# A change to a kernel

A Trainium2 kernel in raw Bass. Each change is traced through the code before it is run; then its result is given, and at the end why.

## The inputs

From the reference program:

~~~python
kernel_name = 'mk_dlrm_tower_d1_rec_r8_78c79f'
~~~

The reference program's inputs, by name, type and shape:

~~~text
dense_ctx: float32 [2048, 16]
ids: int32 [2048, 32]
tbl_0: float32 [1250, 64]
tbl_1: float32 [1250, 64]
tbl_2: float32 [125000, 64]
tbl_3: float32 [1250, 64]
tbl_4: float32 [1250, 64]
tbl_5: float32 [1250, 64]
tbl_6: float32 [1000, 64]
tbl_7: float32 [12500, 64]
tbl_8: float32 [1000, 64]
tbl_9: float32 [1000, 64]
tbl_10: float32 [1250, 64]
tbl_11: float32 [125000, 64]
tbl_12: float32 [125000, 64]
tbl_13: float32 [12500, 64]
tbl_14: float32 [12500, 64]
tbl_15: float32 [12500, 64]
tbl_16: float32 [12500, 64]
tbl_17: float32 [1000, 64]
tbl_18: float32 [1000, 64]
tbl_19: float32 [1250, 64]
tbl_20: float32 [1000, 64]
tbl_21: float32 [1250, 64]
tbl_22: float32 [1250, 64]
tbl_23: float32 [12500, 64]
tbl_24: float32 [1000, 64]
tbl_25: float32 [12500, 64]
tbl_26: float32 [1000, 64]
tbl_27: float32 [12500, 64]
tbl_28: float32 [1000, 64]
tbl_29: float32 [1000, 64]
tbl_30: float32 [1000, 64]
tbl_31: float32 [1000, 64]
W_top1: float32 [512, 512]
b_top1: float32 [512]
W_top2: float32 [512, 256]
b_top2: float32 [256]
W_top3: float32 [256, 1]
~~~

## The kernel

This version passes the check below. Parts that the changes do not touch are left out, as marked.

~~~python
from contextlib import ExitStack
import numpy as np
import concourse.bass as bass
from concourse import mybir
F32 = mybir.dt.float32
BF16 = mybir.dt.bfloat16
I32 = mybir.dt.int32
U32 = mybir.dt.uint32
ALU = mybir.AluOpType
ACT = mybir.ActivationFunctionType
AX = mybir.AxisListType
P = 128
BATCH = 2048
D = 64
TILES = BATCH // P
GROUPS = 4
GT = TILES // GROUPS
GB = GT * P
ROWS = [1250, 1250, 125000, 1250, 1250, 1250, 1000, 12500, 1000, 1000, 1250, 125000, 125000, 12500, 12500,
        12500, 12500, 1000, 1000, 1250, 1000, 1250, 1250, 12500, 1000, 12500, 1000, 12500, 1000, 1000, 1000, 1000]
FIELDS = len(ROWS)
SMALL = sorted((f for f in range(FIELDS) if ROWS[f] < 2000), key=lambda f: -ROWS[f])
MIDDLE = [f for f in range(FIELDS) if 2000 <= ROWS[f] < 20000]
LARGE = [f for f in range(FIELDS) if ROWS[f] >= 20000]
NSMALL, NBIG, NMID = len(SMALL), len(LARGE), len(MIDDLE)
NSTREAM = NSMALL + NMID
ORDER = SMALL + LARGE + MIDDLE
BIG0 = NSMALL
MID0 = NSMALL + NBIG
assert (NSMALL, NBIG, NMID) == (21, 3, 8)
HALF = P // 2
QA, QB = 20, 16
PACKS_A = -(-sum(ROWS[f] > HALF * QB for f in SMALL) // 2)
PACKS_B = -(-(NSMALL - 2 * PACKS_A) // 2)
PACKS = PACKS_A + PACKS_B
NA, NB = 2 * PACKS_A, NSMALL - 2 * PACKS_A
SROWS = PACKS_A * QA + PACKS_B * QB
CA_COLS = NA * QA
SCOLS = CA_COLS + NB * QB
SCOLS_PAD = 2 * SROWS
CHUNKS = 4
CROWS = SROWS // CHUNKS
QM = -(-12500 // P)
DH = D // 2
SLOT = QM * DH
NSLOT = 4
assert SROWS == 2 * QM and CROWS * D == SLOT and SLOT <= 2 * 2048
assert QA * HALF >= 1250 and QB * HALF >= 1000
Q = [QA] * NA + [QB] * NB + [QM] * NMID
FROWS = 3 * NSTREAM + 2
FPAD = 96
ONE = 3 * NSTREAM
assert FROWS <= FPAD
FEAT_BATCHES = [(0, GT), (GT, TILES - GT)]
FEAT_BANKS = [(0, 0, GT), (1, 0, GT), (0, GT, 6), (0, GT + 6, 6), (1, GT, 6), (1, GT + 6, 6)]
FEAT_NEEDS = [1, 2, 3, 3, 4, 4]
FEAT_BESIDE = {9: (2, 3), 12: (4, 5)}
DENSE = 16
H1, H2 = 512, 256
K1 = FIELDS * (FIELDS - 1) // 2 + DENSE
EARLY = K1 // 2
KE = EARLY // P
MT1, MT2 = H1 // P, H2 // P
MAGIC = 1.5 * 2.0 ** 23
def early_columns():
    c = [(i, 10 + j) for i in range(10) for j in range(10)]
    for a in (0, 10):
        c += [(a + i, a + 5 + j) for i in range(5) for j in range(5)]
    for d in range(1, 5):
        c += [(5 * b + i, 5 * b + i + d) for b in range(4) for i in range(5 - d)]
    c += [(i, 20) for i in range(20)]
    c += [(i, 21) for i in range(21)]
    return c + [(i, 22) for i in range(9)]
def late_columns():
    c = [(i, 22) for i in range(9, 22)] + [(i, 23) for i in range(23)]
    c += [(i, MID0 + m) for m in range(NMID - 1) for i in range(MID0)]
    c += [(24 + i, 27 + j) for i in range(3) for j in range(3)]
    for d in (1, 2):
        c += [(24 + 3 * b + i, 24 + 3 * b + i + d) for b in range(2) for i in range(3 - d)]
    c += [(i, 30) for i in range(24, 30)]
    return c + [(i, 31) for i in range(31)]
C_RECT, C_SQ, C_DIAG, C_20, C_21, C_22 = 16, 116, 166, 206, 226, 247
L_23, L_MID, L_RECT, L_DIAG, L_30, L_31 = 13, 36, 204, 213, 219, 225
assert len(early_columns()) + DENSE == EARLY and len(late_columns()) == K1 - EARLY
assert len(set(early_columns() + late_columns())) == K1 - DENSE
def pack_span(k):
    if k < PACKS_A:
        return 2 * QA * k, 2 * QA * (k + 1)
    a = CA_COLS + 2 * QB * (k - PACKS_A)
    return a, min(a + 2 * QB, SCOLS)
NI = PACKS + GT
SMALL_HOTS = GROUPS * NI
SMALL_PICKS = TILES
AHEAD = 36
def mid_hots(k):
    return SMALL_HOTS + 2 * GROUPS * k
def mid_picks(k):
    return SMALL_PICKS + GROUPS * k
def mid_hots_beside(g, m):
    return [(g, 2 * m), (g, 2 * m + 1)]
MID_PICKS = {(1, 3): 0, (2, 3): 1, (3, 3): 2}
PICKED_EARLY = len(MID_PICKS)
def l1_done(u):
    return MT1 * (u + 1) if u < GROUPS else MT1 * GROUPS + (MT1 + MT2) * (u - GROUPS) + MT1
def dlrm_tower(nc, dense, ids, qconst, hotc, maskc, small, mids, big, w1, b1, w2, b2, w3, out):
    ctx = ExitStack()
    with ctx:
        def sb(name, shape, dt):
            return ctx.enter_context(nc.sbuf_tensor(name, shape, dt))
        def ps(name, shape, dt=F32):
            return ctx.enter_context(nc.psum_tensor(name, shape, dt))
        def sem(name):
            return ctx.enter_context(nc.semaphore(name))
        slots = sb("slots", [P, NSLOT, SLOT], F32)
# ... lines 115 to 137 left out
        msums = sb("msums", [P, QM], F32)
        mparts = sb("mparts", [P, 2, 3, QM], BF16)
# ... lines 140 to 143 left out
        hots = [(area, area, lot, lot)[g][:, hot_at[g]:hot_at[g] + n_hot].bitcast(BF16).rearrange(
            "p (k b) -> p k b", k=PACKS) for g in range(GROUPS)]
        zE = area[:, 0:TILES * EARLY].rearrange("p (t k) -> p t k", t=TILES)
        zL = area[:, TILES * EARLY:TILES * EARLY + GT * EARLY].rearrange("p (t k) -> p t k", t=GT)
        rows = sb("rows", [P, NBIG, TILES, D], F32)
        hotm = sb("hotm", [P, 2, BATCH], BF16)
        masks = sb("masks", [P, 2, GT, SCOLS], BF16)
        maskm = sb("maskm", [P, 2, TILES, QM], BF16)
        prods = sb("prods", [P, TILES * QM], F32)
        prod = prods[:, 0:GT * SCOLS].rearrange("p (t c) -> p t c", t=GT)
        prodm = prods[:, :].rearrange("p (t q) -> p t q", t=TILES)
# ... lines 155 to 164 left out
        psL = ps("psL", [P, 2, 512])
# ... lines 166 to 171 left out
        d_dense = sem("d_dense")
        d_small = [sem(f"d_small{c}") for c in range(CHUNKS)]
        d_half = [sem(f"d_half{i}") for i in range(NSLOT)]
        d_sum = [sem(f"d_sum{i}") for i in range(NSLOT)]
        d_w1 = sem("d_w1")
        d_w2 = sem("d_w2")
        d_vec = sem("d_vec")
        d_big = [[sem(f"d_big{f}_{g}") for g in range(GROUPS)] for f in range(NBIG)]
# ... lines 180 to 186 left out
        dist_done = sem("dist_done")
        hot_done = sem("hot_done")
        small_summed = sem("small_summed")
        mid_summed = sem("mid_summed")
        parts_ready = sem("parts_ready")
        mparts_ready = sem("mparts_ready")
        picked = sem("picked")
        taken = sem("taken")
        zE_ready = sem("zE_ready")
        zL_body = sem("zL_body")
        zL_ready = sem("zL_ready")
# ... lines 198 to 205 left out
        y_copied = sem("y_copied")
        def z_bank(u, c):
            return psZ[:, 0, :] if u < GROUPS or c == 0 else psD[:, 0, :]
        block = ctx.enter_context(nc.Block())
        @block.sync
        def _(sp):
            sp.dma_start(ids_sb[:, :, :], ids).then_inc(d_ids, 16)
            sp.dma_start(q_sb[:, :, :], qconst).then_inc(d_q, 16)
            for c in range(CHUNKS):
                sp.dma_start(lot[:, c * SLOT:(c + 1) * SLOT],
                             small[:, c * SLOT:(c + 1) * SLOT]).then_inc(d_small[c], 16)
            for k in range(NMID):
                if k == NSLOT - 1:
                    sp.wait_ge(featT_done, len(FEAT_BANKS))
                if k >= NSLOT:
                    sp.wait_ge(mid_summed, k - NSLOT + 1)
                sp.dma_start(slots[:, k % NSLOT, :], mids[k][:, 0, :]).then_inc(d_half[k % NSLOT], 16)
                if k == 0:
                    sp.dma_start(dense_sb[:, :, :], dense).then_inc(d_dense, 16)
                    sp.dma_start(b1_sb[:, :], b1).then_inc(d_vec, 16)
                    sp.dma_start(b2_sb[:, :], b2).then_inc(d_vec, 16)
                    sp.dma_start(w3_sb[:, :], w3).then_inc(d_vec, 16)
                    sp.dma_start(w1_sb[:, :, :], w1).then_inc(d_w1, 16)
                if k == NSLOT:
                    sp.dma_start(w2_sb[:, :, :], w2).then_inc(d_w2, 16)
            sp.wait_ge(y_copied, 1)
            sp.dma_start(out, y_sb[:, :]).then_inc(d_out, 16)
            sp.wait_ge(d_out, 16)
        @block.gpsimd
        def _(pool):
            pool.memset(ident[:, :], 0.0).then_inc(ident_zero, 1)
            pool.memset(identb[:, :], 0.0).then_inc(ident_zero, 1)
            pool.wait_ge(ident_zero, 2)
            for m in (identb, ident):
                pool.affine_select(out=m[:, :], in_=m[:, :], compare_op=ALU.not_equal, fill=1.0, base=0,
                                   pattern=[[-1, P]], channel_multiplier=1).then_inc(ident_ready, 1)
            pool.wait_ge(d_ids, 16)
            def gather(f, t):
                pool.indirect_dma_start(
                    out=rows[:, f, t, :], out_offset=None, in_=big[f],
                    in_offset=bass.IndirectOffsetOnAxis(
                        ap=ids_sb[:, t, NSTREAM + f:NSTREAM + f + 1].bitcast(U32), axis=0),
                ).then_inc(d_big[f][t // GT], 16)
            def add_half_rows(k):
                i = k % NSLOT
                pool.wait_ge(d_half[i], 16 * (k // NSLOT + 1))
                pool.dma_start(slots[:, i, :], mids[k][:, 1, :], accum_op=ALU.add,
                               max_dma_last_dim=2 * SLOT).then_inc(d_sum[i], 16)
            for f in (0, 1):
                for t in range(TILES // 2):
                    gather(f, t)
            for t in range(TILES // 2, TILES // 2 + GT):
                gather(0, t)
            add_half_rows(0)
            add_half_rows(1)
            pool.wait_ge(picked, SMALL_PICKS)
            add_half_rows(2)
            for t in range(TILES // 2 + GT, TILES):
                gather(0, t)
            for t in range(TILES // 2, TILES):
                gather(1, t)
            add_half_rows(3)
            for t in range(TILES):
                gather(2, t)
                if t == 5:
                    add_half_rows(4)
                if t == 11:
                    add_half_rows(5)
            for k in range(6, NMID):
                add_half_rows(k)
        @block.scalar
        def _(act):
            n = 0
            act.dma_start(hotc_sb[:, :], hotc).then_inc(d_const, 16)
            act.dma_start(maskc_sb[:, :], maskc).then_inc(d_const, 16)
            def copy_feat(i):
                which, t0, nt = FEAT_BANKS[i]
                act.wait_ge(featT_done, i + 1)
                act.activation((featAT, featBT)[which][:, t0 * P:(t0 + nt) * P],
                               psH[0:FPAD, i % 2, :].bitcast(BF16)[:, 0:nt * P], ACT.Copy).then_inc(featT_copied, 1)
            def indicator(dst, cols, tiles=None):
                nonlocal n
                act.wait_ge(dist_done, n + 1)
                src = psD[:, n % 3, 0:cols]
                if tiles:
                    src = src.rearrange("p (t q) -> p t q", t=tiles)
                act.activation(dst, src, ACT.Relu, bias=1.0, scale=-1.0).then_inc(hot_done, 1)
                n += 1
            def small_hot(g, i):
                if g == 2 and i == 0:
                    act.wait_ge(small_summed, CHUNKS)
                if g >= 2 and i == PACKS:
                    act.wait_ge(taken, GT * (g - 1))
                if i < PACKS:
                    indicator(hots[g][:, i, :], GB)
                else:
                    indicator(masks[:, g % 2, i - PACKS, :], SCOLS)
            def mid_hot(k, i):
                if k >= 2 and i == 0:
                    act.wait_ge(taken, mid_picks(k - 1))
                if i < GROUPS:
                    indicator(hotm[:, k % 2, i * GB:(i + 1) * GB], GB)
                else:
                    indicator(maskm[:, k % 2, (i - GROUPS) * GT:(i - GROUPS + 1) * GT, :], GT * QM, GT)
            def copy_zT(u, c):
                if u >= 2:
                    act.wait_ge(h_done, l1_done(u - 2))
                act.wait_ge(zT_done, u * KE + c + 1)
                act.activation(zT[:, u % 2, c, :], z_bank(u, c), ACT.Copy).then_inc(zT_copied, 1)
            def early_part(u):
                for m in range(MT1):
                    for k, i in mid_hots_beside(u, m):
                        mid_hot(k, i)
                    act.wait_ge(h_done, MT1 * u + m + 1)
                    act.activation(h1part[:, u, m, :], psH[:, (MT1 * u + m) % 2, :], ACT.Identity,
                                   bias=b1_sb[:, m:m + 1]).then_inc(part_copied, 1)
                    if u + 1 < GROUPS and m >= MT1 - KE:
                        copy_zT(u + 1, m - (MT1 - KE))
# ... lines 324 to 333 left out
                copy_zT(0, c)
            for g in range(GROUPS):
                early_part(g)
            for k in range(GROUPS, NMID):
                for i in range(2 * GROUPS):
                    mid_hot(k, i)
            for c in range(KE):
# ... lines 341 to 358 left out
        def _(dve):
            v = nc.vector
            done = [0]
            def link(ins):
                done[0] += 1
                ins.then_inc(chain, 1)
                dve.wait_ge(chain, done[0])
            for ft in (featA, featB):
                v.memset(ft[:, :, ONE:FPAD], 1.0)
            link(v.memset(parts[:, :, :], 0.0))
            dve.wait_ge(d_ids, 16)
            dve.wait_ge(d_q, 16)
            def features(ft, t0, nt):
                x, x1, x2 = (ft[:, t0:t0 + nt, i * NSTREAM:(i + 1) * NSTREAM] for i in range(3))
                sq = tmp[2][:, t0:t0 + nt, :]
                link(v.tensor_tensor(sq, x, x, ALU.mult))
                link(v.tensor_copy(x1, sq))
                v.tensor_tensor(x2, sq, x1, ALU.subtract).then_inc(feat_ready, 1)
# ... lines 377 to 389 left out
            def halves(i, half):
                pp = slice(half * HALF, (half + 1) * HALF)
                na = 2 * QA * PACKS_A
                return (parts[pp, i, 0:na].rearrange("p (k h q) -> p k h q", h=2, q=QA)[:, :, half, :],
                        parts[pp, i, na:SCOLS_PAD].rearrange("p (k h q) -> p k h q", h=2, q=QB)[:, :, half, :])
            def small_rows(x, half):
                pp = slice(half * HALF, (half + 1) * HALF)
                na = QA * PACKS_A
                return (x[pp, 0:na].rearrange("p (k q) -> p k q", q=QA),
                        x[pp, na:SROWS].rearrange("p (k q) -> p k q", q=QB))
            def split_small():
                for i, src in ((0, sums), (1, rest)):
# ... lines 402 to 412 left out
                    else:
                        last.then_inc(parts_ready, 1)
            def small_take(g):
                dve.wait_ge(hot_done, NI * (g + 1))
                for t in range(GT):
                    n = g * GT + t
                    dve.wait_ge(picked, n + 1)
                    v.tensor_tensor(prod[:, t, :], psL[:, n % 2, 0:SCOLS], masks[:, g % 2, t, :],
                                    ALU.mult).then_inc(taken, 1)
                dve.wait_ge(taken, GT * (g + 1))
                tt = slice(g * GT, (g + 1) * GT)
                v.reduce_sum(s[:, tt, 0:NA], prod[:, :, 0:CA_COLS].rearrange("p t (f q) -> p t f q", q=QA),
                             axis=AX.X)
                link(v.reduce_sum(s[:, tt, NA:NSMALL],
                                  prod[:, :, CA_COLS:SCOLS].rearrange("p t (f q) -> p t f q", q=QB), axis=AX.X))
            def mid_sums(k):
                ms = msums[:, :]
                dve.wait_ge(d_sum[k % NSLOT], 16 * (k // NSLOT + 1))
                v.reduce_sum(ms, slots[:, k % NSLOT, :].rearrange("p (r d) -> p r d", d=DH),
                             axis=AX.X).then_inc(mid_summed, 1)
                dve.wait_ge(mid_summed, k + 1)
                if k >= 2:
                    dve.wait_ge(picked, mid_picks(k - 1))
                mrest = rest[:, 0:QM]
                link(v.tensor_copy(mparts[:, k % 2, 0, :], ms))
                link(v.tensor_tensor(mrest, ms, mparts[:, k % 2, 0, :], ALU.subtract))
                link(v.tensor_copy(mparts[:, k % 2, 1, :], mrest))
                v.tensor_tensor(mparts[:, k % 2, 2, :], mrest, mparts[:, k % 2, 1, :],
                                ALU.subtract).then_inc(mparts_ready, 1)
            def mid_product(k, g):
                n = mid_picks(k) + g
                tt = slice(g * GT, (g + 1) * GT)
                dve.wait_ge(picked, n + 1)
                v.tensor_tensor(prodm[:, tt, :], psL[:, n % 2, 0:GT * QM].rearrange("p (t q) -> p t q", t=GT),
                                maskm[:, k % 2, tt, :], ALU.mult).then_inc(taken, 1)
            def mid_take(k):
                dve.wait_ge(hot_done, mid_hots(k + 1))
                for g in range(GROUPS):
                    mid_product(k, g)
                dve.wait_ge(taken, mid_picks(k + 1))
                link(v.reduce_sum(s[:, :, MID0 + k:MID0 + k + 1], prodm, axis=AX.X))
            def last_take():
                k = NMID - 1
                dve.wait_ge(hot_done, mid_hots(k + 1))
                for g in range(GROUPS):
                    mid_product(k, g)
                    dve.wait_ge(taken, mid_picks(k) + g + 1)
                    tt = slice(g * GT, (g + 1) * GT)
                    link(v.reduce_sum(s[:, tt, FIELDS - 1:FIELDS], prodm[:, tt, :], axis=AX.X))
                    if g == 0:
                        late_last(0)
            def big_rows(f, g0, g1):
                for g in range(g0, g1):
                    dve.wait_ge(d_big[f][g], 16 * GT)
                tt = slice(g0 * GT, g1 * GT)
                link(v.reduce_sum(s[:, tt, BIG0 + f:BIG0 + f + 1], rows[:, f, tt, :], axis=AX.X))
            def outer(dst, tt, i0, ni, j0, nj):
                nt = tt.stop - tt.start
                return v.tensor_tensor(dst.rearrange("p t (i j) -> p t i j", j=nj),
                                       s[:, tt, i0:i0 + ni].unsqueeze(3).to_broadcast([P, nt, ni, nj]),
                                       s[:, tt, j0:j0 + nj].unsqueeze(2).to_broadcast([P, nt, ni, nj]), ALU.mult)
            def by_one(dst, tt, i0, ni, j):
                nt = tt.stop - tt.start
                return v.tensor_tensor(dst, s[:, tt, i0:i0 + ni],
                                       s[:, tt, j:j + 1].to_broadcast([P, nt, ni]), ALU.mult)
            def diagonal(dst, tt, i0, nb, b, d):
                x = s[:, tt, i0:i0 + nb * b].rearrange("p t (k i) -> p t k i", i=b)
                return v.tensor_tensor(dst.rearrange("p t (k i) -> p t k i", i=b - d),
                                       x[:, :, :, 0:b - d], x[:, :, :, d:b], ALU.mult)
            def early_small(tt):
                v.tensor_copy(zE[:, tt, 0:DENSE], dense_sb[:, tt, :])
                outer(zE[:, tt, C_RECT:C_SQ], tt, 0, 10, 10, 10)
                outer(zE[:, tt, C_SQ:C_SQ + 25], tt, 0, 5, 5, 5)
                outer(zE[:, tt, C_SQ + 25:C_DIAG], tt, 10, 5, 15, 5)
                c = C_DIAG
                for d in range(1, 5):
                    diagonal(zE[:, tt, c:c + 4 * (5 - d)], tt, 0, 4, 5, d)
                    c += 4 * (5 - d)
                by_one(zE[:, tt, C_20:C_21], tt, 0, 20, 20)
            def early_big(tt):
                by_one(zE[:, tt, C_21:C_22], tt, 0, 21, 21)
                by_one(zE[:, tt, C_22:EARLY], tt, 0, 9, 22).then_inc(zE_ready, 1)
            def late_body(g):
                tt = slice(g * GT, (g + 1) * GT)
                by_one(zL[:, :, 0:L_23], tt, 9, 13, 22)
                by_one(zL[:, :, L_23:L_MID], tt, 0, 23, 23)
                v.tensor_tensor(zL[:, :, L_MID:L_RECT].rearrange("p t (j i) -> p t j i", i=MID0),
                                s[:, tt, MID0:FIELDS - 1].unsqueeze(3).to_broadcast([P, GT, NMID - 1, MID0]),
                                s[:, tt, 0:MID0].unsqueeze(2).to_broadcast([P, GT, NMID - 1, MID0]), ALU.mult)
                outer(zL[:, :, L_RECT:L_DIAG], tt, 24, 3, 27, 3)
                diagonal(zL[:, :, L_DIAG:L_DIAG + 4], tt, 24, 2, 3, 1)
                diagonal(zL[:, :, L_DIAG + 4:L_30], tt, 24, 2, 3, 2)
                by_one(zL[:, :, L_30:L_31], tt, 24, 6, 30).then_inc(zL_body, 1)
            def late_last(g):
                tt = slice(g * GT, (g + 1) * GT)
                by_one(zL[:, :, L_31:EARLY], tt, 0, 31, 31).then_inc(zL_ready, 1)
            def late_z(g):
                dve.wait_ge(zT_done, KE * (GROUPS + g))
                late_body(g)
                late_last(g)
            def add_half(g, m):
                if g >= 2 and m == 0:
                    dve.wait_ge(h_done, l1_done(GROUPS + g - 2) + MT2)
                n = l1_done(GROUPS + g) - MT1 + m
                dve.wait_ge(h_done, n + 1)
                if g == 0 and m == 0:
                    dve.wait_ge(part_copied, MT1 * GROUPS)
                v.tensor_tensor(h1T[:, g % 2, m, :], psH[:, n % 2, :], h1part[:, g, m, :],
                                ALU.add).then_inc(h1_added, 1)
            first, second = slice(0, TILES // 2), slice(TILES // 2, TILES)
            for c in range(CHUNKS):
                dve.wait_ge(d_small[c], 16)
                rr = slice(c * CROWS, (c + 1) * CROWS)
                v.reduce_sum(sums[:, rr], small_sb[:, rr, :], axis=AX.X).then_inc(small_summed, 1)
            dve.wait_ge(small_summed, CHUNKS)
            split_small()
            small_take(0)
            small_take(1)
            dve.wait_ge(d_dense, 16)
            early_small(first)
            big_rows(0, 0, 2)
# ... lines 534 to 544 left out
            for k in range(2, NMID):
                mid_sums(k)
                mid_take(k - 1)
                if k == NMID - 2:
                    big_rows(2, 0, 4)
            late_body(0)
            last_take()
            for g in range(GROUPS):
                if 1 <= g < GROUPS - 2:
                    late_z(g + 1)
# ... lines 555 to 561 left out
        def _(pe):
            t_ = nc.tensor
            pe.wait_ge(ident_ready, 2)
            def feat_bank(i):
                which, t0, nt = FEAT_BANKS[i]
                pe.wait_ge(feat_ready, FEAT_NEEDS[i])
                if i >= 2:
                    pe.wait_ge(featT_copied, i - 1)
                o = psH[0:FPAD, i % 2, :].bitcast(BF16)
                for t in range(nt):
                    last = t_.transpose(o[:, t * P:(t + 1) * P], (featA, featB)[which][:, t0 + t, :], identb[:, :])
                last.then_inc(featT_done, 1)
            nd = 0
            def dist_bank():
                nonlocal nd
                if nd >= 3:
                    pe.wait_ge(hot_done, nd - 2)
                nd += 1
                return psD[:, (nd - 1) % 3, :]
            def small_dist(g, i):
                o = dist_bank()
                if i < PACKS:
                    t_.matmul(o, hotc_sb[:, i * P:(i + 1) * P], featAT[:, g * GB:(g + 1) * GB],
                              start=True, stop=True).then_inc(dist_done, 1)
                else:
                    c = (g * GT + i - PACKS) * P
                    t_.matmul(o[:, 0:SCOLS], featBT[:, c:c + P], maskc_sb[:, 0:SCOLS],
                              start=True, stop=True).then_inc(dist_done, 1)
            def mid_dist(k, i):
                o = dist_bank()
                if i < GROUPS:
                    t_.matmul(o, hotc_sb[:, (PACKS + k) * P:(PACKS + k + 1) * P],
                              featAT[:, i * GB:(i + 1) * GB], start=True, stop=True).then_inc(dist_done, 1)
                else:
                    for t in range(GT):
                        c = ((i - GROUPS) * GT + t) * P
                        last = t_.matmul(o[:, t * QM:(t + 1) * QM], featBT[:, c:c + P],
                                         maskc_sb[:, SCOLS + k * QM:SCOLS + (k + 1) * QM], start=True, stop=True)
                    last.then_inc(dist_done, 1)
            def small_pick(g, t):
                if t == 0:
                    pe.wait_ge(hot_done, NI * g + PACKS)
                n = g * GT + t
                if n >= 2:
                    pe.wait_ge(taken, n - 1)
                for k in range(PACKS):
                    c0, c1 = pack_span(k)
                    for i in range(3):
                        last = t_.matmul(psL[:, n % 2, c0:c1], hots[g][:, k, t * P:(t + 1) * P],
                                         parts[:, i, c0:c1], start=(i == 0), stop=(i == 2))
                last.then_inc(picked, 1)
            def mid_pick(k):
                pe.wait_ge(hot_done, mid_hots(k) + GROUPS)
                pe.wait_ge(mparts_ready, k + 1)
                for g in range(GROUPS):
                    n = mid_picks(k) + g
                    pe.wait_ge(taken, n - 1)
                    for t in range(GT):
                        c = (g * GT + t) * P
                        for i in range(3):
                            last = t_.matmul(psL[:, n % 2, t * QM:(t + 1) * QM], hotm[:, k % 2, c:c + P],
                                             mparts[:, k % 2, i, :], start=(i == 0), stop=(i == 2))
                    last.then_inc(picked, 1)
            def transposes(u, c):
                z = zE[:, u * GT:(u + 1) * GT, :] if u < GROUPS else zL
                if u < GROUPS and c == 0:
                    pe.wait_ge(zE_ready, u // 2 + 1)
                if u >= GROUPS:
                    pe.wait_ge(zL_body if c == 0 else zL_ready, u - GROUPS + 1)
                n = u * KE + c
                if u > GROUPS or (u == GROUPS and c == 0):
                    pe.wait_ge(zT_copied, n - 1 if u > GROUPS else n)
                elif u == GROUPS:
                    pe.wait_ge(hot_done, mid_hots(NMID))
                elif n >= 1:
                    pe.wait_ge(zT_copied, n)
                for t in range(GT):
                    last = t_.transpose(z_bank(u, c)[:, t * P:(t + 1) * P], z[:, t, c * P:(c + 1) * P], ident[:, :])
                last.then_inc(zT_done, 1)
            def h_bank_free(n):
                r = n - 2
                if r < 0:
                    return
                if r < MT1 * GROUPS:
                    pe.wait_ge(part_copied, r + 1)
                    return
                g, i = divmod(r - MT1 * GROUPS, MT1 + MT2)
                if i < MT1:
                    pe.wait_ge(h1_added, g * MT1 + i + 1)
                else:
                    pe.wait_ge(h2_ready, g * MT2 + i - MT1 + 1)
            def layer1(u, m):
                n = l1_done(u) - MT1 + m
                h_bank_free(n)
                k0 = 0 if u < GROUPS else KE
                for c in range(KE):
                    pe.wait_ge(zT_copied, u * KE + c + 1)
                    last = t_.matmul(psH[:, n % 2, :], w1_sb[:, k0 + c, m * P:(m + 1) * P], zT[:, u % 2, c, :],
                                     start=(c == 0), stop=(c == KE - 1))
                last.then_inc(h_done, 1)
            def layer2(g, m):
                n = l1_done(GROUPS + g) + m
                h_bank_free(n)
                for c in range(MT1):
                    pe.wait_ge(h1_ready, MT1 * g + c + 1)
                    last = t_.matmul(psH[:, n % 2, :], w2_sb[:, c, m * P:(m + 1) * P], h1T[:, g % 2, c, :],
                                     start=(c == 0), stop=(c == MT1 - 1))
                last.then_inc(h_done, 1)
            def layer3(g):
                if g == 0:
                    pe.wait_ge(taken, mid_picks(NMID))
                pe.wait_ge(h2_ready, MT2 * (g + 1))
                for t in range(GT):
                    for c in range(MT2):
                        last = t_.matmul(psY[:, g * GT + t:g * GT + t + 1], h2T[:, c, t * P:(t + 1) * P],
                                         w3_sb[:, c:c + 1], start=(c == 0), stop=(c == MT2 - 1))
                last.then_inc(y_done, 1)
            feat_bank(0)
            feat_bank(1)
            pe.wait_ge(d_const, 32)
            pe.wait_ge(featT_copied, 2)
            for i in range(NI):
                if i in FEAT_BESIDE:
                    for bank in FEAT_BESIDE[i]:
                        feat_bank(bank)
                small_dist(0, i)
            pe.wait_ge(featT_copied, len(FEAT_BANKS))
            for n_d in range(NI, AHEAD):
                small_dist(*divmod(n_d, NI))
            pe.wait_ge(parts_ready, 1)
            for n_p in range(2 * GT + 2):
                small_pick(*divmod(n_p, GT))
                for n_d in (AHEAD + 2 * n_p, AHEAD + 2 * n_p + 1):
                    small_dist(*divmod(n_d, NI))
            for n_d in range(AHEAD + 2 * (2 * GT + 2), SMALL_HOTS):
                small_dist(*divmod(n_d, NI))
            pe.wait_ge(d_w1, 16)
            for c in range(KE):
                transposes(0, c)
            for g in range(GROUPS):
                for m in range(MT1):
# ... lines 703 to 708 left out
                    if g == 0 and m == 2:
                        for t in range(GT):
                            small_pick(3, t)
                    if g + 1 < GROUPS and m >= MT1 - KE:
                        transposes(g + 1, m - (MT1 - KE))
                    if (g, m) in MID_PICKS:
                        mid_pick(MID_PICKS[g, m])
            for k in range(GROUPS, NMID):
                for i in range(2 * GROUPS):
                    mid_dist(k, i)
                    if i == GROUPS - 1:
                        mid_pick(k - 1)
            mid_pick(NMID - 1)
            pe.wait_ge(d_w2, 16)
            for c in range(KE):
                transposes(GROUPS, c)
# ... lines 725 to 765 left out
def kernel(**inputs):
# ... lines 767 to 769 left out
    from concourse.bass_utils import run_bass_kernel_spmd as _run
    def arr(name):
        return np.asarray(inputs[name])
    def padded(f, parts, q):
        t = arr(f"tbl_{f}")
        full = np.zeros((parts * q, D), t.dtype)
        full[:t.shape[0]] = t
        return full.reshape(parts, q * D)
# ... lines 778 to 785 left out
    rows = list(range(K1 - DENSE, K1))
    for i, j in early_columns() + late_columns():
        a, b = sorted((ORDER[i], ORDER[j]))
        rows.append(first[a] + b - a - 1)
    arrays = {
        "dense": arr("dense_ctx").reshape(P, TILES, DENSE),
        "ids": arr("ids")[:, SMALL + MIDDLE + LARGE].reshape(P, TILES, FIELDS),
        "qconst": qconst, "hotc": hotc, "maskc": maskc,
        "small": np.concatenate(small, axis=1),
    }
    for k in range(NMID):
        arrays[f"mid{k}"] = padded(MIDDLE[k], P, QM).reshape(P, QM, 2, DH).transpose(0, 2, 1, 3).reshape(P, 2, SLOT)
    for n, f in enumerate(LARGE):
        arrays[f"big{n}"] = arr(f"tbl_{f}")
    arrays["w1"] = arr("W_top1")[rows].reshape(K1 // P, P, H1).transpose(1, 0, 2)
    arrays["b1"] = arr("b_top1").reshape(MT1, P).T
    arrays["w2"] = arr("W_top2").reshape(MT1, P, H2).transpose(1, 0, 2)
    arrays["b2"] = arr("b_top2").reshape(MT2, P).T
    arrays["w3"] = arr("W_top3").reshape(MT2, P).T
    arrays = {k: np.ascontiguousarray(a) for k, a in arrays.items()}
    nc = _bacc.Bacc("TRN2", target_bir_lowering=False, num_devices=1)
    ap = {k: nc.dram_tensor(f"in_{k}", a.shape, _mybir.dt.from_np(a.dtype), kind="ExternalInput").ap()
          for k, a in arrays.items()}
    out = nc.dram_tensor("out_y", (P, TILES), _mybir.dt.float32, kind="ExternalOutput").ap()
# ... lines 810 to 815 left out
~~~

## The check

Each version is built for the chip and then run in the instruction-level simulator with its race detector on. The run must end, and the outputs must be finite and agree with the reference within bounds. A version can fail by a data race, a semaphore race, a deadlock, NaN or inf, wrong values, a read of memory that it has not written, or a refusal by the build. The simulator fills memory that was never written with NaN and refuses most reads of bytes that still belong to an earlier tile. The race detector takes semaphore waits and drains, with what follows from them, as order. Queue order serves between TensorE's matmuls and transposes, except in the row-tile case below; on another engine it does not order a compute instruction's write after an earlier compute instruction's read, whatever the distance. It also counts as data races, when nothing orders them, two engines on one PSUM bank and 32-partition quadrant, reads included; two matmuls from different row tiles of one tiling mode into one bank and quadrant; and two Pool instructions in which different Q7 cores both read or both write the same 16 partitions, the cores being counted from each operand's start partition. A wait on an engine's compute instruction covers its earlier compute instructions. Most reads of SBUF or PSUM bytes last written under another tensor's name are refused, padding included.

## Change 1, to the kernel above

~~~diff
--- before.py
+++ after.py
@@ -19,15 +19,19 @@
 ROWS = [1250, 1250, 125000, 1250, 1250, 1250, 1000, 12500, 1000, 1000, 1250, 125000, 125000, 12500, 12500,
         12500, 12500, 1000, 1000, 1250, 1000, 1250, 1250, 12500, 1000, 12500, 1000, 12500, 1000, 1000, 1000, 1000]
 FIELDS = len(ROWS)
+NMID = 5
+NFIRST = 2
 SMALL = sorted((f for f in range(FIELDS) if ROWS[f] < 2000), key=lambda f: -ROWS[f])
 MIDDLE = [f for f in range(FIELDS) if 2000 <= ROWS[f] < 20000]
 LARGE = [f for f in range(FIELDS) if ROWS[f] >= 20000]
-NSMALL, NBIG, NMID = len(SMALL), len(LARGE), len(MIDDLE)
+GATHERED = LARGE + MIDDLE[NMID:]
+NSMALL, NBIG = len(SMALL), len(GATHERED)
 NSTREAM = NSMALL + NMID
-ORDER = SMALL + LARGE + MIDDLE
+ORDER = SMALL + GATHERED[:NFIRST] + MIDDLE[:NMID] + GATHERED[NFIRST:]
 BIG0 = NSMALL
-MID0 = NSMALL + NBIG
-assert (NSMALL, NBIG, NMID) == (21, 3, 8)
+MID0 = NSMALL + NFIRST
+LAST0 = MID0 + NMID
+assert (NSMALL, NBIG, NMID, LAST0) == (21, 6, 5, 28)
 HALF = P // 2
 QA, QB = 20, 16
 PACKS_A = -(-sum(ROWS[f] > HALF * QB for f in SMALL) // 2)
@@ -41,10 +45,10 @@
 CHUNKS = 4
 CROWS = SROWS // CHUNKS
 QM = -(-12500 // P)
-DH = D // 2
-SLOT = QM * DH
+QH = QM // 2
+SLOT = QH * D
 NSLOT = 4
-assert SROWS == 2 * QM and CROWS * D == SLOT and SLOT <= 2 * 2048
+assert SROWS == 2 * QM and CROWS == QH and QM % 2 == 0
 assert QA * HALF >= 1250 and QB * HALF >= 1000
 Q = [QA] * NA + [QB] * NB + [QM] * NMID
 FROWS = 3 * NSTREAM + 2
@@ -72,15 +76,13 @@
     c += [(i, 21) for i in range(21)]
     return c + [(i, 22) for i in range(9)]
 def late_columns():
-    c = [(i, 22) for i in range(9, 22)] + [(i, 23) for i in range(23)]
-    c += [(i, MID0 + m) for m in range(NMID - 1) for i in range(MID0)]
-    c += [(24 + i, 27 + j) for i in range(3) for j in range(3)]
-    for d in (1, 2):
-        c += [(24 + 3 * b + i, 24 + 3 * b + i + d) for b in range(2) for i in range(3 - d)]
-    c += [(i, 30) for i in range(24, 30)]
-    return c + [(i, 31) for i in range(31)]
+    c = [(i, 22) for i in range(9, 22)]
+    c += [(i, MID0 + m) for m in range(NMID) for i in range(MID0)]
+    c += [(MID0 + i, MID0 + i + d) for d in range(1, NMID) for i in range(NMID - d)]
+    c += [(i, j) for j in range(LAST0, FIELDS) for i in range(LAST0)]
+    return c + [(LAST0 + i, LAST0 + i + d) for d in range(1, 4) for i in range(4 - d)]
 C_RECT, C_SQ, C_DIAG, C_20, C_21, C_22 = 16, 116, 166, 206, 226, 247
-L_23, L_MID, L_RECT, L_DIAG, L_30, L_31 = 13, 36, 204, 213, 219, 225
+L_MID, L_DIAG, L_LAST, L_TRI = 13, 128, 138, 250
 assert len(early_columns()) + DENSE == EARLY and len(late_columns()) == K1 - EARLY
 assert len(set(early_columns() + late_columns())) == K1 - DENSE
 def pack_span(k):
@@ -97,9 +99,9 @@
 def mid_picks(k):
     return SMALL_PICKS + GROUPS * k
 def mid_hots_beside(g, m):
-    return [(g, 2 * m), (g, 2 * m + 1)]
-MID_PICKS = {(1, 3): 0, (2, 3): 1, (3, 3): 2}
-PICKED_EARLY = len(MID_PICKS)
+    k = (0, 1, None, 2)[g]
+    return [] if k is None else [(k, 2 * m), (k, 2 * m + 1)]
+MID_PICKS = {(2, b): [(0, b)] for b in range(GROUPS)} | {(3, b): [(1, b)] for b in range(GROUPS)}
 def l1_done(u):
     return MT1 * (u + 1) if u < GROUPS else MT1 * GROUPS + (MT1 + MT2) * (u - GROUPS) + MT1
 def dlrm_tower(nc, dense, ids, qconst, hotc, maskc, small, mids, big, w1, b1, w2, b2, w3, out):
@@ -145,7 +147,11 @@
             "p (k b) -> p k b", k=PACKS) for g in range(GROUPS)]
         zE = area[:, 0:TILES * EARLY].rearrange("p (t k) -> p t k", t=TILES)
         zL = area[:, TILES * EARLY:TILES * EARLY + GT * EARLY].rearrange("p (t k) -> p t k", t=GT)
-        rows = sb("rows", [P, NBIG, TILES, D], F32)
+        rows_first = sb("rows_first", [P, NFIRST, TILES, D], F32)
+        n_last = (NBIG - NFIRST) * GT * D
+        rows_early = sb("rows_early", [P, 2 * n_last], F32)
+        rows_last = [(rows_early, slots[:, 2, :])[g // 2][:, g % 2 * n_last:(g % 2 + 1) * n_last].rearrange(
+            "p (f t d) -> p f t d", f=NBIG - NFIRST, t=GT) for g in range(GROUPS)]
         hotm = sb("hotm", [P, 2, BATCH], BF16)
         masks = sb("masks", [P, 2, GT, SCOLS], BF16)
         maskm = sb("maskm", [P, 2, TILES, QM], BF16)
@@ -172,7 +178,6 @@
         d_dense = sem("d_dense")
         d_small = [sem(f"d_small{c}") for c in range(CHUNKS)]
         d_half = [sem(f"d_half{i}") for i in range(NSLOT)]
-        d_sum = [sem(f"d_sum{i}") for i in range(NSLOT)]
         d_w1 = sem("d_w1")
         d_w2 = sem("d_w2")
         d_vec = sem("d_vec")
@@ -187,7 +192,7 @@
         dist_done = sem("dist_done")
         hot_done = sem("hot_done")
         small_summed = sem("small_summed")
-        mid_summed = sem("mid_summed")
+        half_summed = sem("half_summed")
         parts_ready = sem("parts_ready")
         mparts_ready = sem("mparts_ready")
         picked = sem("picked")
@@ -206,6 +211,9 @@
         y_copied = sem("y_copied")
         def z_bank(u, c):
             return psZ[:, 0, :] if u < GROUPS or c == 0 else psD[:, 0, :]
+        def half_rows(h):
+            return (msums[:, QH * (h % 2):QH * (h % 2 + 1)],
+                    slots[:, h % NSLOT, :].rearrange("p (r d) -> p r d", d=D))
         block = ctx.enter_context(nc.Block())
         @block.sync
         def _(sp):
@@ -214,19 +222,19 @@
             for c in range(CHUNKS):
                 sp.dma_start(lot[:, c * SLOT:(c + 1) * SLOT],
                              small[:, c * SLOT:(c + 1) * SLOT]).then_inc(d_small[c], 16)
-            for k in range(NMID):
-                if k == NSLOT - 1:
+            for h in range(2 * NMID):
+                if h == NSLOT - 1:
                     sp.wait_ge(featT_done, len(FEAT_BANKS))
-                if k >= NSLOT:
-                    sp.wait_ge(mid_summed, k - NSLOT + 1)
-                sp.dma_start(slots[:, k % NSLOT, :], mids[k][:, 0, :]).then_inc(d_half[k % NSLOT], 16)
-                if k == 0:
+                if h >= NSLOT:
+                    sp.wait_ge(half_summed, h - NSLOT + 1)
+                sp.dma_start(slots[:, h % NSLOT, :], mids[h // 2][:, h % 2, :]).then_inc(d_half[h % NSLOT], 16)
+                if h == 1:
                     sp.dma_start(dense_sb[:, :, :], dense).then_inc(d_dense, 16)
                     sp.dma_start(b1_sb[:, :], b1).then_inc(d_vec, 16)
                     sp.dma_start(b2_sb[:, :], b2).then_inc(d_vec, 16)
                     sp.dma_start(w3_sb[:, :], w3).then_inc(d_vec, 16)
                     sp.dma_start(w1_sb[:, :, :], w1).then_inc(d_w1, 16)
-                if k == NSLOT:
+                if h == 2 * NMID - 1:
                     sp.dma_start(w2_sb[:, :, :], w2).then_inc(d_w2, 16)
             sp.wait_ge(y_copied, 1)
             sp.dma_start(out, y_sb[:, :]).then_inc(d_out, 16)
@@ -242,37 +250,26 @@
             pool.wait_ge(d_ids, 16)
             def gather(f, t):
                 pool.indirect_dma_start(
-                    out=rows[:, f, t, :], out_offset=None, in_=big[f],
+                    out=rows_first[:, f, t, :] if f < NFIRST else rows_last[t // GT][:, f - NFIRST, t % GT, :],
+                    out_offset=None, in_=big[f],
                     in_offset=bass.IndirectOffsetOnAxis(
                         ap=ids_sb[:, t, NSTREAM + f:NSTREAM + f + 1].bitcast(U32), axis=0),
                 ).then_inc(d_big[f][t // GT], 16)
-            def add_half_rows(k):
-                i = k % NSLOT
-                pool.wait_ge(d_half[i], 16 * (k // NSLOT + 1))
-                pool.dma_start(slots[:, i, :], mids[k][:, 1, :], accum_op=ALU.add,
-                               max_dma_last_dim=2 * SLOT).then_inc(d_sum[i], 16)
             for f in (0, 1):
                 for t in range(TILES // 2):
                     gather(f, t)
             for t in range(TILES // 2, TILES // 2 + GT):
                 gather(0, t)
-            add_half_rows(0)
-            add_half_rows(1)
-            pool.wait_ge(picked, SMALL_PICKS)
-            add_half_rows(2)
             for t in range(TILES // 2 + GT, TILES):
                 gather(0, t)
             for t in range(TILES // 2, TILES):
                 gather(1, t)
-            add_half_rows(3)
-            for t in range(TILES):
-                gather(2, t)
-                if t == 5:
-                    add_half_rows(4)
-                if t == 11:
-                    add_half_rows(5)
-            for k in range(6, NMID):
-                add_half_rows(k)
+            for g in range(GROUPS):
+                if g == 2:
+                    pool.wait_ge(half_summed, 2 * NMID - 3)
+                for f in range(NFIRST, NBIG):
+                    for t in range(g * GT, (g + 1) * GT):
+                        gather(f, t)
         @block.scalar
         def _(act):
             n = 0
@@ -334,7 +331,7 @@
                 copy_zT(0, c)
             for g in range(GROUPS):
                 early_part(g)
-            for k in range(GROUPS, NMID):
+            for k in range(3, NMID):
                 for i in range(2 * GROUPS):
                     mid_hot(k, i)
             for c in range(KE):
@@ -427,10 +424,11 @@
                                   prod[:, :, CA_COLS:SCOLS].rearrange("p t (f q) -> p t f q", q=QB), axis=AX.X))
             def mid_sums(k):
                 ms = msums[:, :]
-                dve.wait_ge(d_sum[k % NSLOT], 16 * (k // NSLOT + 1))
-                v.reduce_sum(ms, slots[:, k % NSLOT, :].rearrange("p (r d) -> p r d", d=DH),
-                             axis=AX.X).then_inc(mid_summed, 1)
-                dve.wait_ge(mid_summed, k + 1)
+                for h in (2 * k, 2 * k + 1):
+                    dve.wait_ge(d_half[h % NSLOT], 16 * (h // NSLOT + 1))
+                    dst, src = half_rows(h)
+                    v.reduce_sum(dst, src, axis=AX.X).then_inc(half_summed, 1)
+                dve.wait_ge(half_summed, 2 * k + 2)
                 if k >= 2:
                     dve.wait_ge(picked, mid_picks(k - 1))
                 mrest = rest[:, 0:QM]
@@ -451,21 +449,11 @@
                     mid_product(k, g)
                 dve.wait_ge(taken, mid_picks(k + 1))
                 link(v.reduce_sum(s[:, :, MID0 + k:MID0 + k + 1], prodm, axis=AX.X))
-            def last_take():
-                k = NMID - 1
-                dve.wait_ge(hot_done, mid_hots(k + 1))
-                for g in range(GROUPS):
-                    mid_product(k, g)
-                    dve.wait_ge(taken, mid_picks(k) + g + 1)
-                    tt = slice(g * GT, (g + 1) * GT)
-                    link(v.reduce_sum(s[:, tt, FIELDS - 1:FIELDS], prodm[:, tt, :], axis=AX.X))
-                    if g == 0:
-                        late_last(0)
             def big_rows(f, g0, g1):
                 for g in range(g0, g1):
                     dve.wait_ge(d_big[f][g], 16 * GT)
                 tt = slice(g0 * GT, g1 * GT)
-                link(v.reduce_sum(s[:, tt, BIG0 + f:BIG0 + f + 1], rows[:, f, tt, :], axis=AX.X))
+                link(v.reduce_sum(s[:, tt, BIG0 + f:BIG0 + f + 1], rows_first[:, f, tt, :], axis=AX.X))
             def outer(dst, tt, i0, ni, j0, nj):
                 nt = tt.stop - tt.start
                 return v.tensor_tensor(dst.rearrange("p t (i j) -> p t i j", j=nj),
@@ -492,20 +480,31 @@
             def early_big(tt):
                 by_one(zE[:, tt, C_21:C_22], tt, 0, 21, 21)
                 by_one(zE[:, tt, C_22:EARLY], tt, 0, 9, 22).then_inc(zE_ready, 1)
+            def tall(dst, tt, i1, j0, nj):
+                nt = tt.stop - tt.start
+                return v.tensor_tensor(dst.rearrange("p t (j i) -> p t j i", i=i1),
+                                       s[:, tt, j0:j0 + nj].unsqueeze(3).to_broadcast([P, nt, nj, i1]),
+                                       s[:, tt, 0:i1].unsqueeze(2).to_broadcast([P, nt, nj, i1]), ALU.mult)
             def late_body(g):
                 tt = slice(g * GT, (g + 1) * GT)
-                by_one(zL[:, :, 0:L_23], tt, 9, 13, 22)
-                by_one(zL[:, :, L_23:L_MID], tt, 0, 23, 23)
-                v.tensor_tensor(zL[:, :, L_MID:L_RECT].rearrange("p t (j i) -> p t j i", i=MID0),
-                                s[:, tt, MID0:FIELDS - 1].unsqueeze(3).to_broadcast([P, GT, NMID - 1, MID0]),
-                                s[:, tt, 0:MID0].unsqueeze(2).to_broadcast([P, GT, NMID - 1, MID0]), ALU.mult)
-                outer(zL[:, :, L_RECT:L_DIAG], tt, 24, 3, 27, 3)
-                diagonal(zL[:, :, L_DIAG:L_DIAG + 4], tt, 24, 2, 3, 1)
-                diagonal(zL[:, :, L_DIAG + 4:L_30], tt, 24, 2, 3, 2)
-                by_one(zL[:, :, L_30:L_31], tt, 24, 6, 30).then_inc(zL_body, 1)
+                by_one(zL[:, :, 0:L_MID], tt, 9, 13, 22)
+                tall(zL[:, :, L_MID:L_DIAG], tt, MID0, MID0, NMID).then_inc(zL_body, 1)
+                c = L_DIAG
+                for d in range(1, NMID):
+                    diagonal(zL[:, :, c:c + NMID - d], tt, MID0, 1, NMID, d)
+                    c += NMID - d
             def late_last(g):
                 tt = slice(g * GT, (g + 1) * GT)
-                by_one(zL[:, :, L_31:EARLY], tt, 0, 31, 31).then_inc(zL_ready, 1)
+                for f in range(NFIRST, NBIG):
+                    dve.wait_ge(d_big[f][g], 16 * GT)
+                link(v.reduce_sum(s[:, tt, LAST0:FIELDS].rearrange("p t f -> p f t"), rows_last[g],
+                                  axis=AX.X))
+                tall(zL[:, :, L_LAST:L_TRI], tt, LAST0, LAST0, 4)
+                c = L_TRI
+                for d in range(1, 4):
+                    last = diagonal(zL[:, :, c:c + 4 - d], tt, LAST0, 1, 4, d)
+                    c += 4 - d
+                last.then_inc(zL_ready, 1)
             def late_z(g):
                 dve.wait_ge(zT_done, KE * (GROUPS + g))
                 late_body(g)
@@ -545,10 +544,9 @@
             for k in range(2, NMID):
                 mid_sums(k)
                 mid_take(k - 1)
-                if k == NMID - 2:
-                    big_rows(2, 0, 4)
+            mid_take(NMID - 1)
             late_body(0)
-            last_take()
+            late_last(0)
             for g in range(GROUPS):
                 if 1 <= g < GROUPS - 2:
                     late_z(g + 1)
@@ -610,18 +608,18 @@
                         last = t_.matmul(psL[:, n % 2, c0:c1], hots[g][:, k, t * P:(t + 1) * P],
                                          parts[:, i, c0:c1], start=(i == 0), stop=(i == 2))
                 last.then_inc(picked, 1)
-            def mid_pick(k):
-                pe.wait_ge(hot_done, mid_hots(k) + GROUPS)
-                pe.wait_ge(mparts_ready, k + 1)
-                for g in range(GROUPS):
-                    n = mid_picks(k) + g
-                    pe.wait_ge(taken, n - 1)
-                    for t in range(GT):
-                        c = (g * GT + t) * P
-                        for i in range(3):
-                            last = t_.matmul(psL[:, n % 2, t * QM:(t + 1) * QM], hotm[:, k % 2, c:c + P],
-                                             mparts[:, k % 2, i, :], start=(i == 0), stop=(i == 2))
-                    last.then_inc(picked, 1)
+            def mid_pick(k, g):
+                if g == 0:
+                    pe.wait_ge(hot_done, mid_hots(k) + GROUPS)
+                    pe.wait_ge(mparts_ready, k + 1)
+                n = mid_picks(k) + g
+                pe.wait_ge(taken, n - 1)
+                for t in range(GT):
+                    c = (g * GT + t) * P
+                    for i in range(3):
+                        last = t_.matmul(psL[:, n % 2, t * QM:(t + 1) * QM], hotm[:, k % 2, c:c + P],
+                                         mparts[:, k % 2, i, :], start=(i == 0), stop=(i == 2))
+                last.then_inc(picked, 1)
             def transposes(u, c):
                 z = zE[:, u * GT:(u + 1) * GT, :] if u < GROUPS else zL
                 if u < GROUPS and c == 0:
@@ -711,14 +709,14 @@
                             small_pick(3, t)
                     if g + 1 < GROUPS and m >= MT1 - KE:
                         transposes(g + 1, m - (MT1 - KE))
-                    if (g, m) in MID_PICKS:
-                        mid_pick(MID_PICKS[g, m])
-            for k in range(GROUPS, NMID):
-                for i in range(2 * GROUPS):
-                    mid_dist(k, i)
-                    if i == GROUPS - 1:
-                        mid_pick(k - 1)
-            mid_pick(NMID - 1)
+                    for k, b in MID_PICKS.get((g, m), []):
+                        mid_pick(k, b)
+            for k in range(2, NMID):
+                if k + 1 < NMID:
+                    for i in range(2 * GROUPS):
+                        mid_dist(k + 1, i)
+                for b in range(GROUPS):
+                    mid_pick(k, b)
             pe.wait_ge(d_w2, 16)
             for c in range(KE):
                 transposes(GROUPS, c)
@@ -789,13 +787,13 @@
         rows.append(first[a] + b - a - 1)
     arrays = {
         "dense": arr("dense_ctx").reshape(P, TILES, DENSE),
-        "ids": arr("ids")[:, SMALL + MIDDLE + LARGE].reshape(P, TILES, FIELDS),
+        "ids": arr("ids")[:, SMALL + MIDDLE[:NMID] + GATHERED].reshape(P, TILES, FIELDS),
         "qconst": qconst, "hotc": hotc, "maskc": maskc,
         "small": np.concatenate(small, axis=1),
     }
     for k in range(NMID):
-        arrays[f"mid{k}"] = padded(MIDDLE[k], P, QM).reshape(P, QM, 2, DH).transpose(0, 2, 1, 3).reshape(P, 2, SLOT)
-    for n, f in enumerate(LARGE):
+        arrays[f"mid{k}"] = padded(MIDDLE[k], P, QM).reshape(P, 2, SLOT)
+    for n, f in enumerate(GATHERED):
         arrays[f"big{n}"] = arr(f"tbl_{f}")
     arrays["w1"] = arr("W_top1")[rows].reshape(K1 // P, P, H1).transpose(1, 0, 2)
     arrays["b1"] = arr("b_top1").reshape(MT1, P).T
~~~

### Trace

1. Hunks in diff order.
- Constants: `NMID = 5`, `NFIRST = 2`, `GATHERED`, new `ORDER`, `MID0 = 23`, `LAST0 = 28`, `QH`, `SLOT = QH * D`.
- `late_columns` and offsets `L_MID, L_DIAG, L_LAST, L_TRI`.
- `mid_hots_beside` and `MID_PICKS`; `PICKED_EARLY` dropped.
- `rows` becomes `rows_first`, `rows_early` and `rows_last`, the last partly inside `slots[:, 2, :]`.
- `d_sum` dropped, `mid_summed` becomes `half_summed`, new `half_rows`.
- SP loads ten half tables; dense and w2 loads move.
- Pool: accumulating DMAs and a `picked` wait go; gathers of fields 3..5 are added.
- ACT: loop `range(3, NMID)`.
- DVE: `mid_sums` by halves, `last_take` removed, `tall` added, `late_body`/`late_last` rewritten.
- PE: `mid_pick(k, g)` split, new placement.
- Host arrays follow the new field order.

2. Counts. The 1250-row fields number 9 and the 1000-row fields 12, so SMALL is 21. MIDDLE is 8 and LARGE is 3, so GATHERED has 3 + 3 = 6. PACKS_A = 5, PACKS_B = 6, NI = 15, SROWS = 196, CROWS = 49, QM = 98, QH = 49. SLOT = 3136, the old 98 * 32. LAST0 = 21 + 2 + 5 = 28. The asserts hold, and the slot layout keeps its size.

3. Do columns and weights still agree? K1 = 512, EARLY = 256, KE = 2. Late columns: 13; + 5*23 = 128; + 10 = 138; + 4*28 = 250; + 6 = 256. These equal L_MID = 13, L_DIAG = 128, L_LAST = 138, L_TRI = 250. `tall` writes `(j i)`, j being the right-hand field, the same nesting as the list. `diagonal` with nb = 1 writes widths 4, 3, 2, 1 and then 3, 2, 1, matching d outer and i inner. The pairs are (i,22), (i,23..27), those within 23..27, (i,28..31), and those within 28..31; none repeats. Host weight rows come from the same lists.

4. Ids and tables. The id order is SMALL, MIDDLE[:5], GATHERED, and `gather` reads column 26 + f, which is GATHERED[f]. `s` column 21 + f for f < 2 and 28 + (f - 2) otherwise follow ORDER. A mid table is reshaped to (P, 2, 3136), so half 0 holds rows 0..48 and half 1 rows 49..97; `half_rows` puts them at msums 0:49 and 49:98. Values are consistent.

5. Slot reuse by SP. For h = 4 SP waits `half_summed` >= 1, the read of half 0 in slot 0. For h = 9 it waits >= 6, the read of half 5 in slot 1. DVE waits `d_half[h % 4]` at 16, 32 or 48; for h = 8 it is 48 on slot 0. Each reload is issued only after a DVE read that itself waited for the full previous count, so two DMAs never overlap on one semaphore. The slot 3 wait on `featT_done` stays, at h = 3.

6. Suspicion: can gathers for groups 2 and 3 overwrite slot 2 too early? n_last = 4*4*64 = 1024, so they use 0:2048 of 3136. Slot 2 carries h = 2 and 6 only. Pool waits `half_summed` >= 7, and the seventh increment is the reduction of h = 6. That reduction waited for `d_half[2]` >= 32. The last read and last load are both ordered first. The tensor name is still `slots`, so `late_last(2)` reads bytes written under that name.

7. Gather completion. Each `d_big[f][g]` gets four gathers, 64 in all, and `late_last` waits `16 * GT` = 64 for f = 2..5. `big_rows` does so for f = 0, 1. The Trainium skill requires the full count before DMA data counts as landed, and every wait here is for the full count. `rows_early` is written whole for a group before it is read. The removed `picked` wait stood before an accumulation into slot 2; that accumulation is gone, and the gathers of fields 0 and 1 after it go to `rows_first`, their own tensor.

8. DVE hazards in `mid_sums`. Both half reductions come before `dve.wait_ge(half_summed, 2 * k + 2)`, so the copy reads settled msums. The earlier k's msums readers are linked. The final unlinked subtraction of k reads `rest`; the next write of `rest` comes after later linked waits, which cover it.

9. mparts and hotm reuse. `mid_sums(2)` waits picked >= 20, all picks of k = 0. ACT `mid_hot(2, 0)` waits taken >= 20, `mid_hot(3, 0)` 24, `mid_hot(4, 0)` 28. Taken by product k means its pick is finished too. The split `mid_pick` waits for hots and mparts at g = 0 only, and those waits cover all four indicators and all three parts; later g follow on the same queue.

10. Does a cycle arise? Small hots end at 60, then k = 0 and 1 to 76 in g = 0 and 1, none in g = 2, k = 2 to 84 in g = 3. PE at (2, b) issues picks 16..19; `mid_pick(0, 3)` needs taken >= 18. At (3, 2), pick 22 needs taken >= 21, the first product of `mid_take(1)`. DVE gets there after `mid_sums(2)` (picked 20, halves 4 and 5) and hot_done 76, all earlier than that PE point. ACT's `mid_hot(2, 0)` needs taken 20, whose picks were issued in g = 2.

11. Tail of that loop. k = 2: `mid_dist(3, *)` needs up to five hots of k = 3, which need taken 24; picks 20..23 are already issued. Then picks of 2. k = 3: dists of 4 need taken 28, whose picks 24..27 are issued, and `mid_take(2)` needs hot_done 84. k = 4: only picks. `mid_take(3)` needs 92 and `mid_take(4)` needs 100. ACT's loop covers k = 3 and 4, so both sides count 60 + 40 = 100. `hot_done` >= 100 then frees psD for `transposes(4, 1)`, and layer3's taken >= 36 equals 16 + 20.

12. Pool and SP in the same graph: half_summed 7 needs `mid_sums(3)`, which needs picked 24 and SP loads, never the group 2 gathers. w2 now waits half_summed >= 6, reached in `mid_sums(2)`, before PE's `d_w2` wait needs it. d_dense comes after h = 1 with no slot wait ahead. No cycle.

13. Suspicion: `zL_body` now fires before the diagonals. Chunk 0 is columns 0..127, and the increment sits on the instruction ending at column 128. The diagonals at 128..137 belong to chunk 1, which waits `zL_ready` on a later DVE instruction, and that covers them. `late_z` still waits `zT_done` for both chunks of the previous group before rewriting zL.

14. `late_last` operands: input [P, f 4, t 4, 64], reduced over d, output `s[:, tt, 28:32]` viewed as p f t, 4 by 4. Both are fp32 in SBUF and stay in the partition. `link` orders it before `tall`. `late_body(0)` needs column 27, which linked `mid_take(4)` has written.

15. Space: rows grow from 12288 to 8192 + 8192 bytes, +4096 per partition. Tensors sized by NMID or NSTREAM are likely to shrink, but their declarations are left out, so the total cannot be formed.

16. Left-out lines: aliases of `slots`, the early DVE calls, PE lines beside layer1, lookup constants, and any use of `PICKED_EARLY`. None is guessed at.

17. Weighing: nothing printed fails. The riskiest new access is the gather into `slots[:, 2, :]`, closed by `pool.wait_ge(half_summed, 2 * NMID - 3)`. The next is the early `zL_body`, closed by L_DIAG = 128. The forecast is a pass, with the remaining risk in space and unseen lines.

Verdict before the run: it passes the check (chance of passing: 85 in 100).

### Result

The version passed the check. It also gave the right result on a Trainium2 chip.

## Why change 1 passed

A near version deadlocked:

~~~text
DeadlockException: Deadlock detected!
simulate(): machine quiescent with 10 timeline(s) still parked — deadlock:
  Core 0: DVE waits for PE, PE waits for ACT, ACT waits for DVE.
  Core 0: DVE is stuck at I-934 (TensorTensor, kernel.py:444): picked (Sem152) is 18 and must be >= 19. PE I-2026 (Matmult, kernel.py:620) would add 1, but comes 15 instructions after I-2008, where PE is stuck; 17 more instructions would add to it.
  Core 0: PE is stuck at I-2008 (Matmult, kernel.py:591): hot_done (Sem147) is 76 and must be >= 77. ACT I-589 (Activation, kernel.py:289) would add 1, but comes 1 instruction after I-588, where ACT is stuck; 23 more instructions would add to it.
[cut]
~~~

From that version to this one:

~~~diff
--- before.py
+++ after.py
@@ -100,7 +100,7 @@
     return SMALL_PICKS + GROUPS * k
 def mid_hots_beside(g, m):
-    return [(g, 2 * m), (g, 2 * m + 1)]
-MID_PICKS = {(1, 3): [(0, 0)], (2, 0): [(0, 1)], (2, 1): [(0, 2)], (2, 2): [(0, 3)],
-             (3, 0): [(1, 0)], (3, 1): [(1, 1)], (3, 2): [(1, 2)], (3, 3): [(1, 3)]}
+    k = (0, 1, None, 2)[g]
+    return [] if k is None else [(k, 2 * m), (k, 2 * m + 1)]
+MID_PICKS = {(2, b): [(0, b)] for b in range(GROUPS)} | {(3, b): [(1, b)] for b in range(GROUPS)}
 def l1_done(u):
     return MT1 * (u + 1) if u < GROUPS else MT1 * GROUPS + (MT1 + MT2) * (u - GROUPS) + MT1
@@ -332,5 +332,5 @@
             for g in range(GROUPS):
                 early_part(g)
-            for k in range(GROUPS, NMID):
+            for k in range(3, NMID):
                 for i in range(2 * GROUPS):
                     mid_hot(k, i)
@@ -712,9 +712,8 @@
                     for k, b in MID_PICKS.get((g, m), []):
                         mid_pick(k, b)
-            for b in range(GROUPS):
-                mid_pick(2, b)
-            for i in range(2 * GROUPS):
-                mid_dist(NMID - 1, i)
-            for k in range(3, NMID):
+            for k in range(2, NMID):
+                if k + 1 < NMID:
+                    for i in range(2 * GROUPS):
+                        mid_dist(k + 1, i)
                 for b in range(GROUPS):
                     mid_pick(k, b)
~~~

The easiest break is the loop from picks to products to indicators. `mid_hot(2, 0)` waits `taken` >= `mid_picks(1)` = 20, because it reuses the `hotm` half of k = 0. So picks 16 to 19 must be ahead on the PE queue of any distance that needs a k = 2 indicator. `k = (0, 1, None, 2)[g]` does this: no middle distances stand in g = 2, all four picks of k = 0 do, and k = 2 starts in g = 3.

The near version spread the same picks over (1, 3), (2, 0), (2, 1), (2, 2) but kept k = 2 beside g = 2. Its k = 2 distances are numbers 76 to 83. Number 79, the fourth, waits `hot_done` >= 77 under `pe.wait_ge(hot_done, nd - 2)`. ACT is parked just before that increment, likely on `taken` >= 20. DVE needs `picked` >= 19, which is pick 18, queued behind PE's stop: the message's 18, 19, 76 and 77. The original kernel issued all of `mid_pick(0)` at (1, 3), which protected it.

Hunks 2 and 3 move the k = 3 work after the loop on ACT and PE alike, so both still reach 100. The rule comes from the code's waits and in-order queues; the message confirms the cycle.

The trace in hindsight. The forecast was right. Steps 10 and 11 decided it: taken 20 for `mid_hot(2, 0)`, with picks 16 to 19 issued in g = 2; five k = 3 hots (nd = 91, wait 89) behind taken 24; and 60 + 40 = 100 all recount. Step 17 ranks the gather into `slots[:, 2, :]` as the riskiest access and passes over the pick order that the near version breaks, though step 10 had closed that. Step 10 places the distances beside layer 1, which rests on left-out lines. The pass settles the doubts of steps 15 and 16 about space and unseen lines.

To carry over. When a pick loop is spread out among other work on one in-order queue, check for each reused buffer half that every pick which frees it is issued before the first distance whose bank wait needs an indicator of the new owner. Count the banks: with three, the fourth distance is the one that waits.
